# A change to a kernel

A Trainium2 kernel in raw Bass for eight cores. Each change is traced through the code before it is run; then its result is given, and at the end why.

## The inputs

From the reference program:

~~~python
kernel_name = 'mk_recurrent_d2_jaxref_r8_a1a90c'
~~~

The reference program's inputs, by name, type and shape, before any split over the cores:

~~~text
L0_attn_x: float32 [4, 1024, 128]
L0_attn_g1: float32 [128]
L0_attn_b1: float32 [128]
L0_attn_Wqkv_a: float32 [128, 384]
L0_attn_bqkv_a: float32 [384]
L0_attn_Wp_a: float32 [128, 128]
L0_attn_bp_a: float32 [128]
L0_attn_Wqkv_s: float32 [128, 384]
L0_attn_bqkv_s: float32 [384]
L0_attn_Wo_s: float32 [128, 128]
L0_attn_bo_s: float32 [128]
L0_attn_Wo: float32 [128, 128]
L0_attn_bo: float32 [128]
L0_attn_gm: float32 [128]
L0_attn_bm: float32 [128]
L0_attn_W1: float32 [128, 512]
L0_attn_b1m: float32 [512]
L0_attn_W2: float32 [512, 128]
L0_attn_b2m: float32 [128]
L0_ffn_W_fc: float32 [512, 128]
L0_ffn_ln_w: float32 [512]
L0_ffn_ln_b: float32 [512]
L0_ffn_W_proj: float32 [128, 512]
L1_attn_wq: float32 [1024, 128]
L1_attn_wk: float32 [1024, 128]
L1_attn_wv: float32 [1024, 128]
L1_attn_wo: float32 [128, 1024]
L1_ffn_w_gate: float32 [352, 128]
L1_ffn_w_up: float32 [352, 128]
L1_ffn_w_down: float32 [128, 352]
~~~

## The kernel

This version passes the check below. Parts that the changes do not touch are left out, as marked.

~~~python
from contextlib import ExitStack
import numpy as np
import concourse.bass as bass
from concourse import mybir
F32 = mybir.dt.float32
F32R = mybir.dt.float32r
BF16 = mybir.dt.bfloat16
I32 = mybir.dt.int32
ALU = mybir.AluOpType
ACT = mybir.ActivationFunctionType
X = mybir.AxisListType.X
NB, L, C = 1, 1024, 128
NCORES, NSEQ = 8, 4
P = 128
T = L // P
H0, E0 = 16, 8
GH = 4
HH = 2 * GH
# ... lines 19 to 21 left out
QB = 16
WIN_SCALE = float(np.float32(1) / np.sqrt(np.float32(E0)))
L1_SCALE = float(E1) ** -0.5
NEG = -1e30
LN_EPS = 1e-5
C_ID, C_KLE, C_JGT, C_BLK, C_CAUS, C_SELA, C_SELB, C_HM, C_HMS, C_H4, C_PICK = (
    0, 128, 256, 384, 512, 768, 896, 1024, 1032, 1040, 1044)
C_N = 1046
W_QKVA, W_QKVS, W_PA, W_OS, W_O, W_1, W_2, W_FC, W_PROJ = 0, 384, 768, 896, 1024, 1152, 1664, 2176, 2688
W_N = 3200
V_G1, V_B1, V_BQA, V_BKA, V_BQS, V_BKS, V_BPA, V_BOS, V_GM, V_BM, V_B1M, V_LNW, V_LNB = (
    0, 1, 2, 3, 4, 5, 6, 7, 8, 9, 10, 14, 18)
V_N = 22
# ... lines 35 to 43 stand in the diff
    + [(f"w1_{f}", "a", (0, 1, 3, 2)[f]) for f in range(FB)] + [("mlp", "v", 0)]
# ... lines 45 to 52 left out
    def __init__(self, sem, per_seq, before=0):
        self.sem, self.per_seq, self.before = sem, per_seq, before
    def __call__(self, b, count):
        return self.sem, b * self.per_seq + (self.before + count)
TQ = T // 2
# ... lines 58 to 63 left out
NPAIR = H1 // 2
# ... lines 65 to 72 left out
def ring_order():
    uses = [("k", 0, 0), ("k", 0, 1), ("q", 0)]
    for i in range(NPAIR + 2):
        p, r, more = i - 1, i - 2, i + 1 < NPAIR
        pair = 0 <= p < NPAIR
# ... lines 78 to 86 left out
        uses += [("t", p, 0, 1)] if pair else []
        uses += [("v", m) for m in range(4, V_AHEAD)] if i == 0 else []
        uses += [("t", p, 4, 1), ("t", p, 4, 0), ("t", p, 3, 1)] if pair else []
# ... lines 90 to 95 stand in the diff
T_ORDER = ((0, 1, 2, 4, 3), (1, 2, 0, 4, 3))
HALF = TQ // 2 * FI
WN = 2 * 3 * P + FI
FP4_STEPS = 18
def program(nc, x, head_w, wv_t, wo_t, wtab, vtab, rtab, ctab, w_gate, w_up, w_down, out):
    with ExitStack() as ctx:
        def sb(name, shape, dt=F32):
            return ctx.enter_context(nc.sbuf_tensor(name, shape, dt))
        def sem(name):
            return ctx.enter_context(nc.semaphore(name))
        def sig(name, per_seq, before=0):
            return Signal(sem(name), per_seq, before)
        cst = sb("cst", [P, C_N])
        vec = sb("vec", [P, V_N])
        row = sb("row", [P, R_N])
        ident = cst[:, C_ID:C_ID + P]
        hmask = cst[:, C_HM:C_HM + HH]
        hmask_s = cst[:, C_HMS:C_HMS + HH]
        gmask = cst[:, C_H4:C_H4 + GH]
        ident_b = sb("ident_b", [P, P], BF16)
        causal_b = sb("causal_b", [P, 2 * P], BF16)
# ... lines 117 to 123 stand in the diff
        bsum = sb("bsum", [P, 1])
# ... lines 125 to 131 left out
        tmp = sb("tmp", [P, T, C])
        st = sb("st", [P, 8, T])
        hst = sb("hst", [P, 5, T])
        xnT = sb("xnT", [P, L])
        xaT = sb("xaT", [P, L])
        wdT = xaT[:, TQ * P:TQ * P + 3 * P].rearrange("p (k n) -> p k n", k=3)
        sumT = sb("sumT", [P, L])
# ... lines 139 to 141 left out
        xc = sumT[:, :].rearrange("p (t c) -> p t c", t=T)
# ... lines 143 to 159 stand in the diff
        nm1 = sb("nm1", [P, 2, 2, TQ])
# ... lines 161 to 166 left out
        with ExitStack() as layer0:
            def sb0(name, shape, dt=F32):
                return layer0.enter_context(nc.sbuf_tensor(name, shape, dt))
# ... lines 170 to 190 stand in the diff
            kT_hi, kT_lo = ([sb1(f"kT_{part}{k}", [P, L], F32R) for k in range(2)] for part in ("hi", "lo"))
            qT_hi, qT_lo = ([sb1(f"qT_{part}{k}", [P, TQ * P], F32R) for k in range(2)] for part in ("hi", "lo"))
# ... lines 193 to 213 left out
        pair = [ctx.enter_context(nc.psum_tensor(f"pair{i}", [P, 2, 512], F32)) for i in range(4)]
# ... lines 215 to 218 left out
        def jflat(name):
            return flat(JOBS[JOB[name]][2])
        def jtiles(name):
            return tiles(JOBS[JOB[name]][2])
        def bank(n):
            return pair[n // 2][:, n % 2, :]
        vec_in = sem("vec_in")
        cst_in = sem("cst_in")
        qkv_in = sem("qkv_in")
        row_in = sem("row_in")
        wts_in = sem("wts_in")
        wstage_in = sem("ffn_weights_in")
        tern_ready = sem("ternary_ready")
# ... lines 232 to 234 left out
        hw_in = sem("hw_in")
        stored = sig("stored", 16)
        pool_const = sem("pool_const")
        filled = sig("filled", len(JOBS))
        by_v = sig("drained_by_vector", sum(e == "v" for _, e, _ in JOBS))
        by_a = sig("drained_by_scalar", sum(e == "a" for _, e, _ in JOBS))
        v_own = sem("v_own")
        stat_in = sig("stat_in", 5)
        rstd_out = sig("rstd_out", 5)
# ... lines 244 to 264 stand in the diff
        lin_pv = sig("lin_pv", 32)
        lin_out = sig("lin_out", T)
        fc_full = sig("fc_filled", T)
# ... lines 268 to 307 left out
        set_v = sem("setup_v")
        set_a = sem("setup_a")
        ready = sem("result_ready")
        block = ctx.enter_context(nc.Block())
# ... lines 312 to 317 stand in the diff
        def ring_bank(*use):
            return bank(RING_BANKS[RING_AT[use] % 3])
# ... lines 320 to 340 left out
        def v_ready(eng, p):
            tiles_done = (p // 4 + 1) * T
            eng.wait_ge(v_by_a, tiles_done // 2)
            eng.wait_ge(v_by_v, tiles_done // 2)
        @block.sync
        def _(sp):
            sp.dma_start(xs[:, :, :], x.rearrange("(t p) c -> p t c", p=P)).then_inc(x_in.sem, 16)
            sp.dma_start(wts[:, W_PA:W_N], wtab[:, W_PA:W_N]).then_inc(wts_in, 16)
# ... lines 349 to 358 stand in the diff
                sp.dma_start(wnat[:, k, 0:2, :], w[0:2 * P, :].rearrange("(t p) c -> p t c", p=P)).then_inc(wstage_in, 16)
                sp.dma_start(wnat[0:FI - 2 * P, k, 2, :], w[2 * P:FI, :]).then_inc(wstage_in, 16)
            sp.dma_start(xn[:, 6:8, :].rearrange("p t c -> p (t c)"), w_down[:, 0:2 * P]).then_inc(wstage_in, 16)
            sp.dma_start(wdn_rest[:, :], w_down[:, 2 * P:FI]).then_inc(wstage_in, 16)
            sp.wait_ge(ready, 1)
            sp.dma_start(out.rearrange("(t p) c -> p t c", p=P), xdq).then_inc(stored.sem, 16)
            sp.wait_ge(*stored(0, 16))
        @block.gpsimd
        def _(pool):
# ... lines 368 to 382 stand in the diff
                pool.tensor_scalar(above, m, half[:, k:k + 1], None, ALU.is_gt).then_inc(tern_own, 1)
                pool.tensor_scalar(below, m, half[:, 2 + k:3 + k], None, ALU.is_lt).then_inc(tern_own, 1)
# ... lines 385 to 401 stand in the diff
                    if n == 0:
                        pool.wait_ge(*feat(b, 2))
                    if n >= 3:
                        pool.wait_ge(*lin_a(b, 4 * (n - 2)))
# ... lines 406 to 419 stand in the diff
                pick = [cst[:, C_PICK + k:C_PICK + k + 1] for k in range(2)]
# ... lines 421 to 476 left out
        def _(act):
            act.dma_start(vec[:, :], vtab).then_inc(vec_in, 16)
            act.dma_start(cst[:, :], ctab).then_inc(cst_in, 16)
            act.dma_start(wts[:, 0:W_PA], wtab[:, 0:W_PA]).then_inc(qkv_in, 16)
            act.dma_start(row[:, :], rtab.partition_broadcast(P)).then_inc(row_in, 16)
            act.wait_ge(cst_in, 16)
            act.wait_ge(vec_in, 16)
# ... lines 484 to 493 stand in the diff
                full("xaT")
                act.activation(xaT[:, :], jflat("xaT"), ACT.Identity, bias=vec[:, V_B1:V_B1 + 1],
                               scale=vec[:, V_G1:V_G1 + 1]).then_inc(by_a.sem, 1)
                def features(job, neg_part, pos_part, bias, minus_bias, scale):
                    full(job)
                    act.activation(neg_part[:, :], jflat(job), ACT.Relu, bias=minus_bias, scale=-scale)\
                       .then_inc(feat_neg.sem, 1)
# ... lines 501 to 534 stand in the diff
                    act.wait_ge(*fc_full(b, t + 1))
                    act.activation(hid[:, t, :], bank(4 + t % 2), ACT.Gelu, accum_out=hst[:, 0, t:t + 1])\
                       .then_inc(fc_gelu.sem, 1)
                act.wait_ge(*hid_mean(b, 1))
                for t in range(T):
                    ins = act.activation(h_sq[t], hid[:, t, :], ACT.Square, bias=hst[:, 1, t:t + 1],
                                         accum_out=hst[:, 2, t:t + 1])
# ... lines 542 to 548 left out
                act.activation(sumT[:, :], jflat("sumT"), ACT.Identity, bias=bsum[:, 0:1]).then_inc(by_a.sem, 1)
# ... lines 550 to 682 left out
        def _(dve):
            own = [0]
            def bc(ap, n):
                return ap.unsqueeze(2).broadcast_to([P, ap.shape[1], n])
            def bcm(ap, n):
                return ap.unsqueeze(1).broadcast_to([P, n, ap.shape[1]])
# ... lines 689 to 721 left out
            def scale_xn(link, b):
# ... lines 723 to 726 left out
                dve.tensor_scalar(st[:, 4, :], st[:, 7, :], LN_EPS, None, ALU.add).then_inc(stat_in.sem, 1)
            def scale_xa(b):
                dve.wait_ge(*rstd_out(b, 2))
                dve.wait_ge(*xn_ready(b, 1))
                dve.tensor_tensor(xa[:, :, :], xn[:, :, :], bc(st[:, 5, :], C), ALU.mult).then_inc(xn_ready.sem, 1)
            dve.wait_ge(*x_in(0, 16))
            center(slink, 0, 0, xs[:, :, :])
            scale_xn(slink, 0)
# ... lines 735 to 743 stand in the diff
            dve.tensor_tensor(bsum[:, :], vec[:, V_BPA:V_BPA + 1], vec[:, V_BOS:V_BOS + 1], ALU.add).then_inc(set_v, 1)
            dve.wait_ge(set_pe, 1)
            slink(dve.tensor_scalar(half[:, 0:2], bank(7)[:, 0:2], 1.0 / (FF * C), 1e-6, ALU.mult, ALU.add))
            slink(dve.tensor_scalar(half[:, 2:4], half[:, 0:2], -0.5, None, ALU.mult))
            slink(dve.tensor_scalar(half[:, 0:2], half[:, 0:2], 0.5, None, ALU.mult))
            dve.sem_inc(set_v, 3)
            setup_steps = own[0]
            for b in range(NB):
                own[0] = 0
                def link(ins):
                    own[0] += 1
                    ins.then_inc(v_own, 1)
# ... lines 756 to 842 stand in the diff
                        dve.wait_ge(*lin_pv(b, 4 * (s // 4) - 4))
                    dve.tensor_tensor(am[s % 8][:, :, :], bank(s % 4).rearrange("p (j r) -> p j r", j=GH),
                                      bcm(cst[:, C_KLE:C_KLE + P], GH), ALU.mult).then_inc(lin_am.sem, 1)
                def lin_extract(n):
                    at = slice(n * P, (n + 1) * P)
# ... lines 848 to 855 left out
                dve.tensor_scalar(z1[:, :], jflat("den"), 1e-6, None, ALU.add).then_inc(by_v.sem, 1)
# ... lines 857 to 1011 left out
                dve.tensor_tensor(xdq, tmp[:, 0:TQ, :], resid, ALU.add).then_inc(ready, 1)
        @block.tensor
        def _(pe):
# ... lines 1015 to 1021 stand in the diff
                def begin(name):
                    k = before_on_pair(JOB[name])
                    if k is not None:
                        drained(pe, b, JOBS[k][0])
                def end(ins):
                    ins.then_inc(filled.sem, 1)
# ... lines 1028 to 1032 left out
                def wide(name, lhsT, rhs):
                    begin(name)
                    for a in range(2):
                        ins = mm(jflat(name)[:, a * 512:(a + 1) * 512], lhsT, rhs[:, a * 512:(a + 1) * 512])
                    end(ins)
                pe.wait_ge(*xn_ready(b, 2))
# ... lines 1039 to 1051 stand in the diff
                        for a, w in enumerate((W_QKVA, W_QKVS)):
                            at = (t % 4) * 2 * C + a * C
# ... lines 1054 to 1120 stand in the diff
                for n in range(T + 1):
                    if n < T:
# ... lines 1123 to 1125 left out
                        for g in range(4):
                            rows = slice(32 * g, 32 * g + 32)
# ... lines 1128 to 1388 left out
    hw = qk.reshape(2, H1 // 2, 2, E1, C).transpose(0, 3, 1, 2, 4).reshape(P, H1 // 2, 2, C)
# ... lines 1390 to 1404 left out
        tri, full = (f > p) * np.float32(NEG), np.full((P, P), np.float32(NEG))
# ... lines 1406 to 1426 left out
~~~

## The check

Each version is built for the chip and then run in the instruction-level simulator with its race detector on. The run must end, and the outputs must be finite and agree with the reference within bounds. A version can fail by a data race, a semaphore race, a deadlock, NaN or inf, wrong values, a read of memory that it has not written, or a refusal by the build. The simulator fills memory that was never written with NaN and refuses most reads of bytes that still belong to an earlier tile.

## Change 1, to the kernel above

~~~diff
--- before.py
+++ after.py
@@ -35,9 +35,11 @@
 R_BV, R_BO, R_B2 = 0, 256, 384
 R_N = 512
 JOBS = (
-    [("xaT", "a", 0), ("ks", "a", 1), ("qa", "a", 2), ("ka", "v", 3), ("qs", "a", 1), ("xnT", "v", 0),
-     ("v0", "v", 2), ("v1", "v", 3),
-     ("ktok", "a", 2), ("kv", "v", 3),
+    [("xaT", "a", 0), ("ka", "v", 1), ("qa", "v", 2), ("ks", "a", 3)]
+    + [(f"KT{t}", "av"[t % 2], t) for t in range(4)]
+    + [("qs", "a", 0)]
+    + [(f"QT{t}", "av"[t % 2], (t + 1) % 4) for t in range(4)]
+    + [("xnT", "v", 1), ("v0", "v", 3), ("v1", "v", 2),
      ("den", "v", 2), ("inter", "a", 3),
      ("sumT", "a", 0), ("fT_0", "a", 1), ("mixed", "v", 2), ("fT_1", "a", 3), ("fT_2", "a", 0), ("fT_3", "a", 1),
      ("ffn", "a", 3), ("hT", "a", 2)]
@@ -90,6 +92,7 @@
         uses += [("v", m) for m in v_tiles_of(i)]
         uses += [("x", name) for name in X_AT.get(i, ())]
     return uses
+VPAD = 24 + 32 * H0
 RING = ring_order()
 RING_AT = {use: at for at, use in enumerate(RING)}
 RING_BANKS = (4, 5, 7)
@@ -117,7 +120,7 @@
         sel = [cst[:, C_SELA:C_SELA + P], cst[:, C_SELB:C_SELB + P]]
         neg = sb("neg", [P, P])
         mhalf = sb("mhalf", [P, T])
-        bqa_m = sb("bqa_m", [P, HH])
+        bqa_s = sb("bqa_s", [P, 1])
         bqs_s = sb("bqs_s", [P, 1])
         bqs_neg = sb("bqs_neg", [P, 1])
         bks_neg = sb("bks_neg", [P, 1])
@@ -143,17 +146,25 @@
         wnat = xn[:, 0:2 * 3, :].rearrange("p (k t) c -> p k t c", k=2)
         wdn_rest = sb("wdn_rest", [P, FI - 2 * P])
         wstage = ((xn[:, :, :].rearrange("p t c -> p (t c)"), slice(0, T * C)), (wdn_rest[:, :], slice(T * C, WN)))
+        with ExitStack() as splits:
+            qa_hi, qa_lo, ka_hi, ka_lo = (splits.enter_context(nc.sbuf_tensor(name, [P, L], F32R))
+                                          for name in ("qa_hi", "qa_lo", "ka_hi", "ka_lo"))
         probs = sb("probs", [P, 12 * 512])
         quarter = [probs[:, k * 512:(k + 1) * 512].rearrange("p (j r) -> p j r", j=GH) for k in range(12)]
-        pr, ext = quarter[0:3] + quarter[11:12], quarter[10]
+        ext = quarter[10]
         am = quarter[0:8]
-        ptc, ptp = quarter[3:5] + quarter[7:8], quarter[5:7] + quarter[8:9]
+        pr = quarter[0:3]
+        whole = quarter[3:9]
+        sum_flat = sumT[:, :].rearrange("p (k j r) -> p k j r", k=2, j=GH)
+        own_p = quarter[9:12] + [sum_flat[:, k, :, :] for k in range(2)]
         nmx = sb("nmx", [P, 4, GH])
-        den = sb("den", [P, 4, GH])
-        rdn = sb("rdn", [P, 4, GH])
+        den = sb("den", [P, 2, H0])
+        rdn = sb("rdn", [P, H0])
+        rdT_w = sb("rdT_w", [P, P])
         red = sb("red", [P, P])
-        poke = sb("poke", [P, 4])
         red2 = sb("red2", [P, P])
+        with ExitStack() as selectors:
+            pick_rep = selectors.enter_context(nc.sbuf_tensor("pick_rep", [P, 4, 4, P], F32R))
         hw = sb("hw", [P, H1 // 2, 2, C])
         wv = sb("wv", [P, H1 * E1])
         wo = sb("wo", [P, NPAIR, C])
@@ -170,21 +181,24 @@
             wts = sb0("wts", [P, W_N])
             wfc = wts[:, W_FC:W_FC + FF]
             wproj = wts[:, W_PROJ:W_PROJ + FF].rearrange("p (f n) -> p f n", f=FB)
+            with ExitStack() as window:
+                KT, QT = ([window.enter_context(nc.sbuf_tensor(f"{name}{t}", [P, L], F32R)) for t in range(4)]
+                          for name in ("KT", "QT"))
             big = sb0("big", [P, 8 * L])
             big0, big1 = big[:, 0:4 * L], big[:, 4 * L:8 * L]
-            qam = big[:, :].rearrange("p (n j r) -> p n j r", n=T, j=HH)
             h1T = big0[:, :].rearrange("p (f r) -> p f r", f=FB)
             hid = big0[:, :].rearrange("p (t n) -> p t n", t=T)
             hidT = big1[:, :].rearrange("p (f r) -> p f r", f=FB)
             h_sq = [big1[:, t * 512:(t + 1) * 512] for t in range(T)]
             work = sb0("work", [P, 10 * L])
-            kaT, qf, kf, z0, z1, z2, z3, interT, ktok_, state_ = (work[:, k * L:(k + 1) * L] for k in range(10))
+            rdenT, qf, kf, z0, z1, z2, z3, interT, ktok_, state_ = (work[:, k * L:(k + 1) * L] for k in range(10))
             ktok, state = (w.rearrange("p (t c) -> p t c", t=T) for w in (ktok_, state_))
             val = sb0("val", [P, T, 2 * C])
-            rdenT = kaT
             winT = sb0("winT", [P, L])
             linT = sb0("linT", [P, L])
-            vdiff = interT.rearrange("p (t c) -> p t c", t=T)
+            v_pad = sb0("v_pad", [P, 3, VPAD])
+            vd_pad = sb0("vd_pad", [P, 2, VPAD])
+            own_p = own_p + [linT[:, 0:GH * P].rearrange("p (j r) -> p j r", j=GH)]
         if True:
             def sb1(name, shape, dt=F32):
                 return ctx.enter_context(nc.sbuf_tensor(name, shape, dt))
@@ -244,21 +258,32 @@
         xn_ready = sig("xn_ready", 5)
         feat_neg = sig("feat_neg", 2)
         feat_exp = sig("feat_exp", 2)
-        feat = sig("features", 3)
-        state_step = sig("state_step", T - 2)
+        feat = sig("features", 2)
+        den_in = sig("denominator_products", 1)
+        state_step = sig("state_step", T - 1)
         win_scores = sig("win_scores", 32)
         win_max = sig("win_max", 32)
         win_exp = sig("win_exp", 32)
-        win_rden = sig("win_rden", 32)
-        win_norm = sig("win_norm", 32)
+        win_rden = sig("win_rden", T)
+        win_rd = sig("win_rden_transposed", T)
+        win_rdT = sig("win_rdenT_ready", T)
         win_tr = sig("win_tr", 32)
-        win_pt = sig("win_pt", 32)
-        win_pc = sig("win_pc", 32)
-        masked_q = sig("masked_q", 1)
+        win_w_a = sig("win_probsT_by_scalar", 16)
+        win_w_v = sig("win_probsT_by_vector", 16)
+        win_own = sig("win_own_masked", 32)
+        v_padded = sig("v_padded", 2 * T - 1)
+        kv_out = sig("kv_products", 2)
+        kv_full = sig("kv_filled", 2)
+        ktok_full = sig("ktok_filled", 2)
+        ktok_out = sig("ktok_ready", 2)
+        scan_out = sig("key_sums", 1)
+        split_hi = sig("split_hi", 2)
+        zero_reps = sem("selectors_zeroed")
+        reps = sem("selectors_ready")
+        wq_scaled = sem("wq_scaled")
         xb_ready = sig("xb_ready", 1)
-        vdiff_ready = sig("vdiff_ready", 1)
         qfm_ready = sig("qfm_ready", T)
-        win_pv = sig("win_pv", 32)
+        win_pv = sig("win_pv", T)
         win_out = sig("win_out", T)
         lin_a = sig("lin_a", 32)
         lin_am = sig("lin_am", 32)
@@ -312,6 +337,13 @@
         def drained(eng, b, name):
             k = JOB[name]
             eng.wait_ge(*(by_v if JOBS[k][1] == "v" else by_a)(b, drained_count(k)))
+        def win_ready(eng, u):
+            eng.wait_ge(*(win_w_v if u % 2 else win_w_a)(0, u // 2 + 1))
+        def pad_window(ap, h):
+            at = 24 + 32 * h - 8 * (h % GH)
+            return ap[:, at:at + 32]
+        def pad_heads(ap):
+            return ap[:, 24:24 + 32 * H0].rearrange("p (h z) -> p h z", z=32)[:, :, 0:E0]
         def scores_of(j, h):
             at = 512 if j == 0 else 0
             return flat(h)[:, at:at + WIDTH[j]]
@@ -349,10 +381,11 @@
             sp.wait_ge(x_in.sem, 16)
             sp.wait_ge(wts_in, 16)
             sp.wait_ge(row_in, 16)
-            sp.dma_start(hw[:, :, :, :], head_w).then_inc(hw_in, 16)
             sp.dma_start(wv[:, :], wv_t).then_inc(hw_in, 16)
             for k in range(2):
                 sp.dma_start(wo[k * E1:(k + 1) * E1, :, :], wo_t[:, k * NPAIR:(k + 1) * NPAIR, :]).then_inc(hw_in, 16)
+            drained(sp, 0, "QT3")
+            sp.dma_start(hw[:, :, :, :], head_w).then_inc(hw_in, 16)
             sp.wait_ge(xb_ready.sem, 1)
             drained(sp, 0, "xnT")
             for k, w in enumerate((w_gate, w_up)):
@@ -368,15 +401,19 @@
             pool.memset(mhalf[:, :], -0.5).then_inc(pool_const, 1)
             pool.memset(ones[:, :], 1.0).then_inc(pool_const, 1)
             pool.memset(neg[:, :], NEG).then_inc(pool_const, 1)
-            pool.wait_ge(pool_const, 3)
+            pool.memset(pick_rep[:, :, :, :].bitcast(F32), 0.0).then_inc(zero_reps, 1)
+            pool.memset(v_pad[:, :, :], 0.0).then_inc(pool_const, 1)
+            pool.memset(vd_pad[:, :, :], 0.0).then_inc(pool_const, 1)
+            pool.wait_ge(pool_const, 5)
             def rstd(b, k, dst, src):
                 pool.wait_ge(*stat_in(b, k + 1))
                 pool.tensor_tensor(dst, src, mhalf[:, :], ALU.pow).then_inc(rstd_out.sem, 1)
-            def first_norms(b):
-                rstd(b, 0, st[:, 3, :], st[:, 2, :])
-                rstd(b, 1, st[:, 5, :], st[:, 4, :])
-            first_norms(0)
-            pool.wait_ge(set_v, 15)
+            rstd(0, 0, st[:, 3, :], st[:, 2, :])
+            pool.wait_ge(qkv_in, 16)
+            wq = wts[:, W_QKVA:W_QKVA + C]
+            pool.tensor_scalar(wq, wq, WIN_SCALE, 0.0, ALU.mult, ALU.add).then_inc(wq_scaled, 1)
+            rstd(0, 1, st[:, 5, :], st[:, 4, :])
+            pool.wait_ge(set_v, 8)
             for k, w in enumerate((W_FC, W_PROJ)):
                 m = wts[:, w:w + FF]
                 above, below = ((linT, sumT)[k][:, n * FF:(n + 1) * FF] for n in range(2))
@@ -385,17 +422,6 @@
                 pool.wait_ge(tern_own, 2 * (k + 1))
                 pool.tensor_tensor(m, above, below, ALU.subtract).then_inc(tern_ready, 1)
             for b in range(NB):
-                steps = [0]
-                def step(ins):
-                    steps[0] += 1
-                    ins.then_inc(p_own.sem, 1)
-                def link(ins):
-                    step(ins)
-                    pool.wait_ge(*p_own(b, steps[0]))
-                drained(pool, b, "v1")
-                pool.wait_ge(row_in, 16)
-                pool.tensor_tensor(vdiff[:, 1:T, :], val[:, 1:T, 0:C], val[:, 0:T - 1, 0:C], ALU.subtract)\
-                    .then_inc(vdiff_ready.sem, 1)
                 pool.tensor_tensor(xa[:, :, :], xn[:, :, :], row[:, R_BO:R_BO + C].unsqueeze(1)
                                    .broadcast_to([P, T, C]), ALU.add).then_inc(xb_ready.sem, 1)
                 def mask_queries(n):
@@ -406,14 +432,43 @@
                     pool.tensor_tensor(qfm[n % 3], qf[:, n * P:(n + 1) * P].unsqueeze(1).broadcast_to([P, GH, P]),
                                        gmask.unsqueeze(2).broadcast_to([P, GH, P]), ALU.mult)\
                         .then_inc(qfm_ready.sem, 1)
-                for s in range(4 * T):
-                    if s in (12, 18, 24):
-                        mask_queries((s - 12) // 6)
-                    pool.wait_ge(*win_rden(b, s + 1))
-                    p = pr[s % 4]
-                    pool.tensor_tensor(p[:, :, :], p[:, :, :],
-                                       rdn[:, s % 4, :].unsqueeze(2).broadcast_to([P, GH, P]),
-                                       ALU.mult).then_inc(win_norm.sem, 1)
+                def pad_values(n):
+                    if n == 0:
+                        drained(pool, b, "v1")
+                    if n >= 2:
+                        pool.wait_ge(*win_pv(b, n - 1))
+                    heads = lambda t: val[:, t, 0:C].rearrange("p (h e) -> p h e", e=E0)
+                    if n:
+                        pool.tensor_tensor(pad_heads(vd_pad[:, n % 2, :]), heads(n), heads(n - 1), ALU.subtract)\
+                            .then_inc(v_padded.sem, 1)
+                    pool.tensor_copy(pad_heads(v_pad[:, n % 3, :]), heads(n)).then_inc(v_padded.sem, 1)
+                def win_mask(u):
+                    win_ready(pool, u)
+                    if u >= 6:
+                        pool.wait_ge(*win_pv(b, (u - 6) // 4 + 1))
+                    pool.tensor_tensor(own_p[u % 6], whole[u % 6],
+                                       cst[:, C_KLE:C_KLE + P].unsqueeze(1).broadcast_to([P, GH, P]), ALU.mult)\
+                        .then_inc(win_own.sem, 1)
+                def state_sums():
+                    pool.wait_ge(*kv_out(b, 2))
+                    pool.tensor_copy(state[:, 1, :], tmp[:, 0, :]).then_inc(state_step.sem, 1)
+                    for n in range(2, T):
+                        pool.wait_ge(*state_step(b, n - 1))
+                        pool.tensor_tensor(state[:, n, :], state[:, n - 1, :], tmp[:, n - 1, :], ALU.add)\
+                            .then_inc(state_step.sem, 1)
+                for n in range(T + 1):
+                    if n < T:
+                        pad_values(n)
+                    for u in range(4 * n - 3, 4 * n + 1):
+                        if 0 <= u < 4 * T:
+                            win_mask(u)
+                    if n in (2, 3, 4):
+                        mask_queries(n - 2)
+                    if n == 5:
+                        pool.wait_ge(*scan_out(b, 1))
+                        pool.tensor_tensor(z2[:, :], z0[:, :], qf[:, :], ALU.mult).then_inc(den_in.sem, 1)
+                    if n == 6:
+                        state_sums()
                 for n in range(3, T):
                     mask_queries(n)
                 rstd(b, 2, hst[:, 4, :], hst[:, 3, :])
@@ -484,10 +539,16 @@
             for dst, src, n in ((ident_b, C_ID, P), (causal_b, C_CAUS, 2 * P)):
                 act.activation(dst[:, :], cst[:, src:src + n], ACT.Copy).then_inc(set_a, 1)
             act.wait_ge(wts_in, 16)
+            id4 = ident.rearrange("p (g t e) -> p t g e", t=4, e=E0)
+            act.wait_ge(zero_reps, 1)
+            for k, reps_of in enumerate(((0, 1), (2, 3), (0, 2), (1, 3))):
+                to = pick_rep[:, k, :, :].rearrange("p t (g r e) -> p t g r e", r=4, e=E0)
+                for rep in reps_of:
+                    act.activation(to[:, :, :, rep, :], id4, ACT.Copy).then_inc(reps, 1)
             for k, w in enumerate((W_FC, W_PROJ)):
                 act.activation(gate[:, 4 * k:4 * k + 4, :].rearrange("p t c -> p (t c)"), wts[:, w:w + FF], ACT.Abs,
                                accum_out=rsum[:, k:k + 1]).then_inc(abs_sums, 1)
-            act.wait_ge(set_v, 12)
+            act.wait_ge(set_v, 5)
             for b in range(NB):
                 def full(name):
                     act.wait_ge(*filled(b, JOB[name] + 1))
@@ -501,34 +562,57 @@
                     act.activation(pos_part[:, :], jflat(job), ACT.Relu, bias=bias, scale=scale).then_inc(by_a.sem, 1)
                     act.wait_ge(*feat_neg(b, 1 if job == "ks" else 2))
                     act.activation(neg_part[:, :], neg_part[:, :], ACT.Exp, scale=-1.0).then_inc(feat_exp.sem, 1)
+                def split_hi_part(name, hi, bias):
+                    full(name)
+                    act.activation(hi[:, :], jflat(name), ACT.Identity, bias=bias).then_inc(split_hi.sem, 1)
+                def copy_rep(name, dst):
+                    full(name)
+                    act.activation(dst[:, :], jflat(name), ACT.Copy).then_inc(by_a.sem, 1)
+                split_hi_part("ka", ka_hi, vec[:, V_BKA:V_BKA + 1])
+                split_hi_part("qa", qa_hi, bqa_s[:, 0:1])
                 features("ks", z2, z3, vec[:, V_BKS:V_BKS + 1], bks_neg[:, 0:1], 1.0)
-                full("qa")
-                for j in range(HH):
-                    ins = act.activation(qam[:, 0:T // 2, j, :], jtiles("qa")[:, 0:T // 2, :], ACT.Identity,
-                                         bias=bqa_m[:, j:j + 1], scale=hmask_s[:, j:j + 1])
-                ins.then_inc(by_a.sem, 1)
+                copy_rep("KT0", KT[0])
+                copy_rep("KT2", KT[2])
                 features("qs", z0, z1, bqs_s[:, 0:1], bqs_neg[:, 0:1], WIN_SCALE)
-                full("ktok")
-                act.activation(ktok[:, :, :], jtiles("ktok"), ACT.Copy).then_inc(by_a.sem, 1)
-                def copy_transposed(s):
-                    act.wait_ge(*win_tr(b, s + 1))
-                    if s >= 3:
-                        act.wait_ge(*win_pv(b, s - 2))
-                    act.activation(ptp[s % 3][:, :, :].rearrange("p j r -> p (j r)"), bank(4 + s % 2), ACT.Copy)\
-                       .then_inc(win_pc.sem, 1)
-                for s in range(4 * T):
-                    if s >= 3:
-                        copy_transposed(s - 3)
-                    act.wait_ge(*win_max(b, s + 1))
-                    if s >= 4:
-                        act.wait_ge(*win_tr(b, s - 3))
-                    S = pair[s % 2][:, :, :].rearrange("p a n -> p (a n)").rearrange("p (j k) -> p j k", j=GH)
+                copy_rep("QT0", QT[0])
+                copy_rep("QT2", QT[2])
+                def win_whole(u):
+                    act.wait_ge(*win_tr(b, u + 1))
+                    if u >= 6:
+                        act.wait_ge(*win_pv(b, (u - 6) // 4 + 1))
+                    act.activation(whole[u % 6].rearrange("p j r -> p (j r)"), bank(6), ACT.Copy).then_inc(win_w_a.sem, 1)
+                def win_exps(u):
+                    act.wait_ge(*win_max(b, u + 1))
+                    if u >= 3:
+                        act.wait_ge(*win_tr(b, u - 2))
+                    S = pair[u % 3][:, :, :].rearrange("p a n -> p (a n)").rearrange("p (j k) -> p j k", j=GH)
                     for j in range(GH):
-                        ins = act.activation(pr[s % 4][:, j, :], S[:, j, P:2 * P], ACT.Exp,
-                                             bias=nmx[:, s % 4, j:j + 1], accum_out=den[:, s % 4, j:j + 1])
+                        h = GH * (u % 4) + j
+                        ins = act.activation(pr[u % 3][:, j, :], S[:, j, P:2 * P], ACT.Exp,
+                                             bias=nmx[:, u % 4, j:j + 1], accum_out=den[:, u // 4 % 2, h:h + 1])
                     ins.then_inc(win_exp.sem, 1)
-                for s in range(4 * T - 3, 4 * T):
-                    copy_transposed(s)
+                def win_rdenT(n):
+                    act.wait_ge(*win_rd(b, n + 1))
+                    if n:
+                        act.wait_ge(*win_out(b, n))
+                    act.activation(rdT_w[:, :], bank(6)[:, 0:P], ACT.Copy).then_inc(win_rdT.sem, 1)
+                for n in range(T + 1):
+                    if n:
+                        win_exps(4 * n - 1)
+                        win_whole(4 * n - 2)
+                    if n < T:
+                        win_exps(4 * n)
+                    if n:
+                        win_rdenT(n - 1)
+                    if n in (2, 3):
+                        act.wait_ge(*ktok_full(b, n - 1))
+                        at = slice(4 * (n - 2), 4 * (n - 1))
+                        act.activation(ktok[:, at, :], bank(6).rearrange("p (t c) -> p t c", t=4), ACT.Copy)\
+                           .then_inc(ktok_out.sem, 1)
+                    if n < T:
+                        win_exps(4 * n + 1)
+                        win_whole(4 * n)
+                        win_exps(4 * n + 2)
                 full("inter")
                 act.activation(interT[:, P:L], jflat("inter")[:, P:L], ACT.Copy).then_inc(by_a.sem, 1)
                 for t in range(T):
@@ -735,9 +819,7 @@
             scale_xa(0)
             dve.wait_ge(cst_in, 16)
             dve.wait_ge(vec_in, 16)
-            for j in range(HH):
-                dve.tensor_tensor(bqa_m[:, j:j + 1], hmask_s[:, j:j + 1], vec[:, V_BQA:V_BQA + 1], ALU.mult)\
-                   .then_inc(set_v, 1)
+            dve.tensor_scalar(bqa_s[:, :], vec[:, V_BQA:V_BQA + 1], WIN_SCALE, None, ALU.mult).then_inc(set_v, 1)
             dve.tensor_scalar(bqs_s[:, :], vec[:, V_BQS:V_BQS + 1], WIN_SCALE, None, ALU.mult).then_inc(set_v, 1)
             dve.tensor_scalar(bqs_neg[:, :], vec[:, V_BQS:V_BQS + 1], -WIN_SCALE, None, ALU.mult).then_inc(set_v, 1)
             dve.tensor_scalar(bks_neg[:, :], vec[:, V_BKS:V_BKS + 1], -1.0, None, ALU.mult).then_inc(set_v, 1)
@@ -756,87 +838,91 @@
                     dve.wait_ge(v_own, setup_steps + own[0])
                 def full(name):
                     dve.wait_ge(*filled(b, JOB[name] + 1))
-                full("qa")
-                for j in range(HH):
-                    ins = dve.tensor_scalar(qam[:, T // 2:T, j, :], jtiles("qa")[:, T // 2:T, :],
-                                            hmask_s[:, j:j + 1], bqa_m[:, j:j + 1], ALU.mult, ALU.add)
-                ins.then_inc(masked_q.sem, 1)
-                full("ka")
-                dve.tensor_scalar(kaT[:, :], jflat("ka"), vec[:, V_BKA:V_BKA + 1], None, ALU.add)\
-                   .then_inc(by_v.sem, 1)
-                for k, (pos_part, ee, ff) in enumerate(((z3, z2, kf), (z1, z0, qf))):
-                    if k:
-                        full("xnT")
-                        dve.tensor_copy(xnT[:, :], jflat("xnT")).then_inc(by_v.sem, 1)
-                    dve.wait_ge(*feat_exp(b, k + 1))
+                def split_lo_part(k, name, lo, hi, bias):
+                    dve.wait_ge(*split_hi(b, k))
+                    dve.scalar_tensor_tensor(lo[:, :], jflat(name), bias, hi[:, :], ALU.add, ALU.subtract)\
+                       .then_inc(by_v.sem, 1)
+                def copy_rep(name, dst):
+                    full(name)
+                    dve.tensor_copy(dst[:, :], jflat(name)).then_inc(by_v.sem, 1)
+                def feature(k, pos_part, ee, ff):
+                    dve.wait_ge(*feat_exp(b, k))
                     dve.scalar_tensor_tensor(ff[:, :], ee[:, :], 0.0001, pos_part[:, :], ALU.add, ALU.add)\
                        .then_inc(feat.sem, 1)
+                split_lo_part(1, "ka", ka_lo, ka_hi, vec[:, V_BKA:V_BKA + 1])
+                split_lo_part(2, "qa", qa_lo, qa_hi, bqa_s[:, 0:1])
+                copy_rep("KT1", KT[1])
+                copy_rep("KT3", KT[3])
+                feature(1, z3, z2, kf)
+                copy_rep("QT1", QT[1])
+                copy_rep("QT3", QT[3])
+                full("xnT")
+                dve.tensor_copy(xnT[:, :], jflat("xnT")).then_inc(by_v.sem, 1)
+                feature(2, z1, z0, qf)
                 dve.wait_ge(row_in, 16)
                 for k in range(2):
                     full(f"v{k}")
                     dve.tensor_tensor(val[:, 4 * k:4 * k + 4, :],
                                       jflat(f"v{k}").rearrange("p (t n) -> p t n", n=2 * C),
                                       bcm(row[:, R_BV:R_BV + 2 * C], 4), ALU.add).then_inc(by_v.sem, 1)
-                def beside_window(s):
-                    if s == 4:
-                        full("kv")
-                        dve.tensor_tensor(tmp[:, 0:T - 1, :], jtiles("kv")[:, 0:T - 1, :],
-                                          bcm(cst[:, C_BLK:C_BLK + P], T - 1), ALU.mult).then_inc(by_v.sem, 1)
-                    if s == 5:
-                        drained(dve, b, "kv")
-                        link(dve.tensor_copy(state[:, 1, :], tmp[:, 0, :]))
-                    n = s - 4
-                    if 2 <= n < T:
-                        if n > 2:
-                            dve.wait_ge(*state_step(b, n - 2))
-                        dve.tensor_tensor(state[:, n, :], state[:, n - 1, :], tmp[:, n - 1, :], ALU.add)\
-                           .then_inc(state_step.sem, 1)
-                    if s == T + 4:
-                        dve.wait_ge(*feat(b, 2))
-                        link(dve.tensor_tensor_scan(z0[:, :], kf[:, :], kf[:, :], 0.0, ALU.add, ALU.bypass))
-                    if s == T + 5:
-                        dve.tensor_tensor(z2[:, :], z0[:, :], qf[:, :], ALU.mult).then_inc(feat.sem, 1)
-                def scores_there(s):
-                    dve.wait_ge(*win_scores(b, s + 1))
-                def win_front(s):
-                    n = s // 4
-                    S = pair[s % 2][:, :, :].rearrange("p a n -> p (a n)").rearrange("p (j k) -> p j k", j=GH)
-                    if s < 4:
-                        scores_there(s)
-                        own[0] += 1
-                        dve.memset(poke[:, s:s + 1], 0.0).then_inc(v_own, 1)
-                    before = S[:, :, 0:P] if n else bcm(neg[:, :], GH)
-                    link(dve.copy_predicated(S[:, :, P:2 * P], bcm(cst[:, C_JGT:C_JGT + P].bitcast(I32), GH), before))
-                    dve.tensor_reduce(nmx[:, s % 4, :], S[:, :, P:2 * P], X, ALU.max, negate=True)\
+                def win_merge(u):
+                    dve.wait_ge(*win_scores(b, u + 1))
+                    S = pair[u % 3][:, :, :].rearrange("p a n -> p (a n)").rearrange("p (j k) -> p j k", j=GH)
+                    before = S[:, :, 0:P] if u >= 4 else bcm(neg[:, :], GH)
+                    own[0] += 1
+                    dve.copy_predicated(S[:, :, P:2 * P], bcm(cst[:, C_JGT:C_JGT + P].bitcast(I32), GH), before)\
+                       .then_inc(v_own, 1)
+                    return own[0]
+                def win_maxima(u, merged):
+                    dve.wait_ge(v_own, setup_steps + merged)
+                    S = pair[u % 3][:, :, :].rearrange("p a n -> p (a n)").rearrange("p (j k) -> p j k", j=GH)
+                    dve.tensor_reduce(nmx[:, u % 4, :], S[:, :, P:2 * P], X, ALU.max, negate=True)\
                        .then_inc(win_max.sem, 1)
-                def win_recip(s):
-                    dve.wait_ge(*win_exp(b, s + 1))
-                    dve.reciprocal(rdn[:, s % 4, :], den[:, s % 4, :]).then_inc(win_rden.sem, 1)
-                def win_mask(s):
-                    dve.wait_ge(*win_pc(b, s + 1))
-                    if s >= 3:
-                        dve.wait_ge(*win_pv(b, s - 2))
-                    if s + 4 < 4 * T:
-                        scores_there(s + 4)
-                    dve.tensor_tensor(ptc[s % 3][:, :, :], ptp[s % 3][:, :, :], bcm(cst[:, C_KLE:C_KLE + P], GH),
-                                      ALU.mult).then_inc(win_pt.sem, 1)
+                def win_whole(u):
+                    dve.wait_ge(*win_tr(b, u + 1))
+                    if u >= 6:
+                        dve.wait_ge(*win_pv(b, (u - 6) // 4 + 1))
+                    dve.tensor_copy(whole[u % 6].rearrange("p j r -> p (j r)"), bank(6)).then_inc(win_w_v.sem, 1)
+                def win_recip(n):
+                    dve.wait_ge(*win_exp(b, 4 * n + 4))
+                    link(dve.reciprocal(rdn[:, :], den[:, n % 2, :]))
+                    dve.tensor_copy(red[:, :].rearrange("p (h e) -> p h e", e=E0), bc(rdn[:, :], E0)).then_inc(win_rden.sem, 1)
+                def win_norm(n):
+                    dve.wait_ge(*win_pv(b, n + 1))
+                    dve.wait_ge(*win_rdT(b, n + 1))
+                    dve.tensor_tensor(winT[:, n * P:(n + 1) * P], bank(7)[:, 0:P], rdT_w[:, :], ALU.mult)\
+                       .then_inc(win_out.sem, 1)
+                def kv_evac(k):
+                    dve.wait_ge(*kv_full(b, k + 1))
+                    m = 4 - k
+                    dve.tensor_tensor(tmp[:, 4 * k:4 * k + m, :], bank(6)[:, 0:m * P].rearrange("p (t c) -> p t c", t=m),
+                                      bcm(cst[:, C_BLK:C_BLK + P], m), ALU.mult).then_inc(kv_out.sem, 1)
+                for n in range(T + 1):
+                    if n >= 1:
+                        win_whole(4 * n - 3)
+                    if n < T:
+                        win_maxima(4 * n, win_merge(4 * n))
+                    if n:
+                        win_recip(n - 1)
+                    if n < T:
+                        merged = win_merge(4 * n + 1)
+                    if n:
+                        win_whole(4 * n - 1)
+                    if n in (4, 5):
+                        kv_evac(n - 4)
+                    if n < T:
+                        win_maxima(4 * n + 1, merged)
+                        win_maxima(4 * n + 2, win_merge(4 * n + 2))
+                        win_maxima(4 * n + 3, win_merge(4 * n + 3))
+                    if n:
+                        win_norm(n - 1)
+                    if n == 4:
+                        dve.tensor_tensor_scan(z0[:, :], kf[:, :], kf[:, :], 0.0, ALU.add, ALU.bypass)\
+                           .then_inc(scan_out.sem, 1)
                 def pick(n):
                     link(dve.tensor_tensor(ext[:, :, :], bank(6 + n % 2).rearrange("p (j r) -> p j r", j=GH),
                                            bc(gmask, P), ALU.mult))
                     return ext[:, :, :].rearrange("p j r -> p r j")
-                def win_extract(n):
-                    dve.wait_ge(*win_pv(b, 4 * n + 4))
-                    dve.tensor_reduce(winT[:, n * P:(n + 1) * P], pick(n), X, ALU.add).then_inc(win_out.sem, 1)
-                for s in range(4 * T + 6):
-                    if 4 <= s < 4 * T + 4:
-                        win_mask(s - 4)
-                    if s < 4 * T:
-                        win_front(s)
-                    if 1 <= s <= 4 * T:
-                        win_recip(s - 1)
-                    if s >= 9 and s % 4 == 1:
-                        win_extract(s // 4 - 2)
-                    beside_window(s)
                 def lin_evac(s):
                     dve.wait_ge(*lin_a(b, s + 1))
                     if s >= 8:
@@ -1015,7 +1101,7 @@
             def mm(o, lhsT, rhs, start=True, stop=True, **kw):
                 return pe.matmul(o, lhsT, rhs, start=start, stop=stop, **kw)
             pe.wait_ge(cst_in, 16)
-            pe.wait_ge(pool_const, 3)
+            pe.wait_ge(pool_const, 5)
             pe.wait_ge(abs_sums, 2)
             mm(bank(7)[:, 0:2], ones[:, :], rsum[:, :]).then_inc(set_pe, 1)
             for b in range(NB):
@@ -1039,13 +1125,27 @@
                 transpose_tiles("xaT", xa)
                 drained(pe, b, "xaT")
                 pe.wait_ge(qkv_in, 16)
+                def replicate(name, t, k, hi, lo):
+                    begin(name)
+                    for a in range(2):
+                        at = slice(a * 512, (a + 1) * 512)
+                        mm(jflat(name)[:, at], pick_rep[:, k, t, :], hi[:, at], stop=False)
+                        ins = mm(jflat(name)[:, at], pick_rep[:, k + 1, t, :], lo[:, at], start=False)
+                    end(ins)
+                wide("ka", wts[:, W_QKVA + C:W_QKVA + 2 * C], xaT)
+                pe.wait_ge(wq_scaled, 1)
+                wide("qa", wts[:, W_QKVA:W_QKVA + C], xaT)
+                pe.wait_ge(set_v, 8)
                 wide("ks", wts[:, W_QKVS + C:W_QKVS + 2 * C], xaT)
-                wide("qa", wts[:, W_QKVA:W_QKVA + C], xaT)
-                pe.wait_ge(set_v, 15)
-                wide("ka", wts[:, W_QKVA + C:W_QKVA + 2 * C], xaT)
+                pe.wait_ge(reps, 8)
+                drained(pe, b, "ka")
+                for t in range(4):
+                    replicate(f"KT{t}", t, 2, ka_hi, ka_lo)
                 wide("qs", wts[:, W_QKVS:W_QKVS + C], xaT)
+                drained(pe, b, "qa")
+                for t in range(4):
+                    replicate(f"QT{t}", t, 0, qa_hi, qa_lo)
                 transpose_tiles("xnT", xn)
-                pe.wait_ge(*masked_q(b, 1))
                 for k in range(2):
                     begin(f"v{k}")
                     for t in range(4 * k, 4 * k + 4):
@@ -1054,67 +1154,91 @@
                             ins = mm(jflat(f"v{k}")[:, at:at + C], xaT[:, t * P:(t + 1) * P],
                                      wts[:, w + 2 * C:w + 3 * C])
                     end(ins)
-                def chunk_products(s):
-                    if s == 0:
-                        begin("ktok")
+                def win_qk(u):
+                    n, g = u // 4, u % 4
+                    if u < 3:
+                        drained(pe, b, ("QT3", "xnT", "v1")[u])
+                        if u == 0:
+                            drained(pe, b, "QT2")
+                    else:
+                        pe.wait_ge(*win_exp(b, u - 2))
+                    S = pair[u % 3][:, :, :].rearrange("p a n -> p (a n)").rearrange("p (j k) -> p j k", j=GH)
+                    lo = (n - 1) * P if n else 0
+                    rows = slice(32 * g, 32 * g + 32)
+                    for j in range(GH):
+                        ins = mm(S[:, j, (0 if n else P):2 * P], QT[j][rows, n * P:(n + 1) * P], KT[j][rows, lo:(n + 1) * P])
+                    ins.then_inc(win_scores.sem, 1)
+                def win_transpose(u):
+                    pe.wait_ge(*win_exp(b, u + 1))
+                    n = u // 4
+                    if u == 0:
+                        drained(pe, b, "v0")
+                    elif u % 4 == 0 and n in (2, 3):
+                        pe.wait_ge(*ktok_out(b, n - 1))
+                    elif u % 4 == 0 and n in (4, 5):
+                        pe.wait_ge(*kv_out(b, n - 3))
+                    elif u % 4 == 0:
+                        pe.wait_ge(*win_rdT(b, n))
+                    else:
+                        win_ready(pe, u - 1)
+                    for j in range(GH):
+                        ins = pe.transpose(bank(6)[:, j * P:(j + 1) * P], pr[u % 3][:, j, :], ident)
+                    ins.then_inc(win_tr.sem, 1)
+                def win_transpose_rden(n):
+                    pe.wait_ge(*win_rden(b, n + 1))
+                    win_ready(pe, 4 * n + 3)
+                    pe.transpose(bank(6)[:, 0:P], red[:, :], ident).then_inc(win_rd.sem, 1)
+                def win_values(n):
+                    pe.wait_ge(*win_own(b, 4 * n + 4))
+                    pe.wait_ge(*v_padded(b, 2 * n + 1))
+                    if n:
+                        pe.wait_ge(*win_out(b, n))
+                    parts = ((vd_pad[:, n % 2, :], own_p), (v_pad[:, (n - 1) % 3, :], whole)) if n else ((v_pad[:, 0, :], own_p),)
+                    for j in range(GH):
+                        for k, (v, p) in enumerate(parts):
+                            for g in range(4):
+                                ins = mm(bank(7)[32 * g:32 * g + 32, 0:P], pad_window(v, GH * g + j),
+                                         p[(4 * n + g) % 6][:, j, :], start=(j == 0 and k == 0),
+                                         stop=(j == GH - 1 and k == len(parts) - 1), skip_group_check=True)
+                    ins.then_inc(win_pv.sem, 1)
+                def key_products(n):
+                    pe.wait_ge(*win_rdT(b, n))
+                    if n in (2, 3):
                         pe.wait_ge(*feat(b, 1))
-                        for t in range(T):
-                            ins = pe.transpose(jtiles("ktok")[:, t, :], kf[:, t * P:(t + 1) * P], ident)
-                        end(ins)
-                    if s == 2:
-                        begin("kv")
-                        drained(pe, b, "ktok")
-                        for n in range(T - 1):
-                            ins = mm(jtiles("kv")[:, n, :], ktok[:, n, :], val[:, n, C:2 * C])
-                        end(ins)
-                for s in range(4 * T + 5):
-                    if s < 2:
-                        drained(pe, b, ("xnT", "qs")[s])
-                    if s == 5:
-                        drained(pe, b, "kv")
-                    if s < 4 * T:
-                        n, g = s // 4, s % 4
-                        rows, j0 = slice(64 * (g // 2), 64 * (g // 2) + 64), GH * (g % 2)
-                        if s >= 2:
-                            pe.wait_ge(*win_exp(b, s - 1))
-                        S = pair[s % 2][:, :, :].rearrange("p a n -> p (a n)").rearrange("p (j k) -> p j k", j=GH)
-                        lo = (n - 1) * P if n else 0
-                        for j in range(GH):
-                            ins = mm(S[:, j, (0 if n else P):2 * P], qam[rows, n, j0 + j, :], kaT[rows, lo:(n + 1) * P])
-                        ins.then_inc(win_scores.sem, 1)
-                    chunk_products(s)
-                    t = s - 3
-                    if 0 <= t < 4 * T:
-                        pe.wait_ge(*win_norm(b, t + 1))
-                        if t >= 2:
-                            pe.wait_ge(*win_pc(b, t - 1))
-                        for j in range(GH):
-                            ins = pe.transpose(bank(4 + t % 2)[:, j * P:(j + 1) * P], pr[t % 4][:, j, :], ident)
-                        ins.then_inc(win_tr.sem, 1)
-                    u = s - 5
-                    if 0 <= u < 4 * T:
-                        n, g = u // 4, u % 4
-                        pe.wait_ge(*win_pt(b, u + 1))
-                        if u == 4:
-                            pe.wait_ge(*vdiff_ready(b, 1))
-                        if g == 0 and n >= 2:
-                            pe.wait_ge(*win_out(b, n - 1))
-                        o = bank(6 + n % 2)[32 * g:32 * g + 32, :]
-                        ch = slice(32 * g, 32 * g + 32)
-                        own_part = ptc[u % 3][:, :, :].rearrange("p j r -> p (j r)")
-                        whole = ptp[u % 3][:, :, :].rearrange("p j r -> p (j r)")
-                        if n:
-                            mm(o, vdiff[:, n, ch], own_part, stop=False)
-                            ins = mm(o, val[:, n - 1, ch], whole, start=False)
-                        else:
-                            ins = mm(o, val[:, n, ch], own_part)
-                        ins.then_inc(win_pv.sem, 1)
-                pe.wait_ge(*feat(b, 3))
+                        for t in range(4 * (n - 2), 4 * (n - 1)):
+                            ins = pe.transpose(bank(6)[:, t % 4 * P:(t % 4 + 1) * P], kf[:, t * P:(t + 1) * P], ident)
+                        ins.then_inc(ktok_full.sem, 1)
+                    else:
+                        pe.wait_ge(*ktok_out(b, 2))
+                        for t in range(4 * (n - 4), min(T - 1, 4 * (n - 3))):
+                            ins = mm(bank(6)[:, t % 4 * P:(t % 4 + 1) * P], ktok[:, t, :], val[:, t, C:2 * C])
+                        ins.then_inc(kv_full.sem, 1)
+                for n in range(T + 1):
+                    if n < T:
+                        win_qk(4 * n)
+                        win_qk(4 * n + 1)
+                    if n:
+                        win_transpose(4 * n - 2)
+                    if n < T:
+                        win_qk(4 * n + 2)
+                    if n:
+                        win_transpose(4 * n - 1)
+                        win_transpose_rden(n - 1)
+                    if n in (2, 3, 4, 5):
+                        key_products(n)
+                    if n < T:
+                        win_qk(4 * n + 3)
+                        win_transpose(4 * n)
+                    if n:
+                        win_values(n - 1)
+                    if n < T:
+                        win_transpose(4 * n + 1)
+                pe.wait_ge(*den_in(b, 1))
                 pe.wait_ge(*win_exp(b, 4 * T))
                 wide("den", cst[:, C_BLK:C_BLK + P], z2)
                 pe.wait_ge(*win_out(b, T))
                 begin("inter")
-                pe.wait_ge(*state_step(b, T - 2))
+                pe.wait_ge(*state_step(b, T - 1))
                 for n in range(1, T):
                     ins = mm(jtiles("inter")[:, n, :], state[:, n, :], qf[:, n * P:(n + 1) * P])
                 end(ins)
~~~

### Trace

1. The hunks, in order.
- JOBS: ka, qa, ks, KT0-3, qs, QT0-3, xnT, v0 and v1 get new PSUM pairs; ktok and kv leave the table.
- Buffers: qa_hi/qa_lo/ka_hi/ka_lo are freed before `probs`; pick_rep is freed before `hw`; KT/QT are freed before `big`. v_pad, vd_pad, rdT_w and bqa_s are new. own_p takes quarters 9-11, sumT and half of linT.
- Semaphores: new families for the window, key and split work.
- SP: the `hw` load moves behind `drained(sp, 0, "QT3")`.
- Pool: more memsets, `wq` scaled in place, `set_v` 15 becomes 8; the block with `drained(pool, b, "v1")`, `row_in` and vdiff goes; padding, masks and state sums come.
- ACT, DVE, PE: split parts, replication, three score pairs, bank 6 for transposes, bank 7 for values.

2. Job order. PE fills xaT, ka, qa, ks, KT0-3, qs, QT0-3, xnT, v0, v1, which is the table's order. ACT drains xaT, ks, KT0, KT2, qs, QT0, QT2. DVE drains ka, qa, KT1, KT3, QT1, QT3, xnT, v0, v1. Both match their subsequences, so `drained_count` stays meaningful. KT1 overwrites pair 1 only after `begin` sees ka drained, and ka's drain itself waits on `split_hi`.

3. `set_v`. DVE now gives bqa_s, bqs_s, bqs_neg, bks_neg and bsum, which is 5, and `dve.sem_inc(set_v, 3)` makes 8. ACT waits 5; PE and Pool wait 8. PE's bank 7 statistic is read before ks takes pair 3, because `pe.wait_ge(set_v, 8)` precedes `wide("ks", ...)`.

4. Replication. `reps` reaches 4*2 = 8. Q rows become [hi, hi, lo, lo] and K rows [hi, lo, hi, lo], so a 32-row contraction gives all four products. KT[t] rows 32g..32g+31 belong to head 4g+t, which agrees with `h = GH * (u % 4) + j`. The selectors die with QT3, after which SP loads `hw`.

5. Window slots. exp(u) waits `win_tr(b, u - 2)` from u = 3, freeing pr[u%3]; qk(u) waits `win_exp(b, u - 2)`, freeing pair u%3. whole[u%6] at u = 6 waits pv 1, at u = 10 waits pv 2, at u = 31 waits pv 7, and slot 25 (window 6) is then read. The pad index for h=15, j=3 is 24+480-24 = 480, ending at 512 of 536. These hold.

6. Does the bank 6 sequence lock? For n=1 PE runs qk4, qk5, tr2 (needs DVE whole 1), qk6, tr3 (needs ACT whole 2), rden 0, qk7, tr4 (needs `win_rdT` 1), values 0, tr5. ACT reaches exp3, whole2, exp4, rdenT 0 in time; DVE reaches whole1, max4, recip 0, merge5, whole3. For n=4, key_products waits rdT 4 and ktok_out 2, then tr16 waits kv_out 1, given by `kv_evac(0)`. At n=8, tr30, tr31, rden 7 and values 7 have their 32 masks. No cycle appears.

7. The scan lost its `feat` wait on DVE. `kv_evac(0)` waits `kv_full`, which follows ktok, which follows PE's `feat(b, 1)`; kf is therefore complete. The two masked denominators go to Pool through `scan_out`. No gap there.

8. Now the removed Pool block and its waits: `drained(pool, b, "v1")` and `pool.wait_ge(row_in, 16)`. The next line stays: `pool.tensor_tensor(xa[:, :, :], xn[:, :, :], row[:, R_BO:R_BO + C]...)`. It overwrites xa and reads row. Who now orders these?

9. The Pool lines between the memsets and that write are all printed. Its waits are pool_const 5, stat_in 1 and 2, qkv_in 16, set_v 8 and the tern_own counts. `drained(pool, b, "v1")` now sits in pad_values(0), which Pool issues after the xa write.

10. Readers of xa: PE's `transpose_tiles("xaT", xa)`, behind `xn_ready(b, 2)`. Could set_v 8 imply that those transposes ended? DVE raises it after `dve.wait_ge(set_pe, 1)`, and set_pe comes from `mm(bank(7)[:, 0:2], ones[:, :], rsum[:, :])`, which PE issues before the loop with the transposes. Thus set_v 8 proves only that the earlier matmul finished. Nothing else Pool waits on derives from xaT being filled or drained: stat_in comes from DVE's normalisation, qkv_in from a DMA, tern_own from Pool itself. Pool may therefore write `xn + bo` over xa while PE still reads it. The engines are independent and meet only through semaphores, as the Trainium skill's architecture page states, so the ternary work standing in between is delay, not order.

11. Row has the same gap. It is written by `act.dma_start(row[:, :], ...).then_inc(row_in, 16)`. Chains into Pool were checked: the printed DVE lines before set_v 8 wait x_in, rstd_out, xn_ready, cst_in, vec_in and set_pe; ACT before abs_sums waits cst_in, vec_in, wts_in and zero_reps; PE before set_pe waits cst_in, pool_const and abs_sums. DVE's own row_in wait comes after setup. The bodies of center and part of scale_xn are left out; no other printed line puts row_in upstream. Nor does qkv_in 16, from the DMA issued just before on the same queue, vouch for row: the Trainium skill's DMA page says that completion is not FIFO per issuing engine, and row is the later one anyway.

12. Remaining places. The SP load into xn waits xb_ready and `drained(sp, 0, "xnT")`, so xn's readers are covered. Pool's masks into sumT and linT follow its own subtracts and the window waits. `hw_in` waits are left out and give no finding. All new vector operands use at most one PSUM tensor, and Pool touches only SBUF.

13. Weighing: the arithmetic, slots and wait graph hold, but the removed waits leave the xa overwrite unordered against PE's transposes, and the row read unordered against its DMA. The missing xa order exists on every schedule, so a race detector should report it whether or not the bytes happen to come out right. Wrong values or a NaN from row would need an unlucky timing and rank behind. The forecast is a data race, most likely on xa or row at Pool's xa write.

Verdict before the run: it fails with a data race (chance of passing: 5 in 100).

### Result

The version failed with a data race.

~~~text
RaceCondition: Single-core race (core 0)
READ(row) without proper synchronization with prior op WRITE(row) that updates row_in to 16, but this READ only waited on row_in >= 0. The prior op is SDMA packets on HWDGE queue of Activation (qActDynamicHW) engines 0,1,2,3,4,5,6,7,8,9,10,11,12,13,14,15 (#3 on engine 0).
Prior Instruction I-411 : ACT DMACopy out=[dt.float32@row_set:[[512, 128], [1, 512]]] in=[dt.float32@rtab_set:[[0, 128], [1, 512]]] queue=qActDynamicHW mode=Copy oob_is_err=True cce_op=AluOpType.bypass single_packet=False ant_dge_precooked=True  update:S[row_in]+=16
Current Instruction I-97 :  PL TensorTensor out=[dt.float32@xa_set:[[1024, 128], [1, 1024]]] in=[dt.float32@xn_set:[[1024, 128], [1, 1024]], dt.float32@row_set+256:[[512, 128], [0, 8], [1, 128]]] op=AluOpType.add  update:S[xb_ready]++1
~~~

## Trying a fix

Step 11 found it: I-97 is Pool's xa write reading row+256, I-411 the load that raises row_in to 16. Step 10's xa overwrite is the same slip. Pool needs row_in 16 and xaT's drain, which follows the transposes reading xa, ahead of this write.

~~~diff
--- before.py
+++ after.py
@@ -423,4 +423,6 @@
                 pool.tensor_tensor(m, above, below, ALU.subtract).then_inc(tern_ready, 1)
             for b in range(NB):
+                drained(pool, b, "xaT")
+                pool.wait_ge(row_in, 16)
                 pool.tensor_tensor(xa[:, :, :], xn[:, :, :], row[:, R_BO:R_BO + C].unsqueeze(1)
                                    .broadcast_to([P, T, C]), ALU.add).then_inc(xb_ready.sem, 1)
~~~

row_in 16 covers the whole load of row. ACT drains xaT only after PE fills it, so the by_a wait for 1 puts the overwrite behind every transpose of xa. No cycle arises: those transposes need rstd_out 2 and ACT's drain needs set_v 5, both supplied without anything Pool issues after this write. No count or buffer changes. The remaining risk is a second fault hidden by the first, perhaps in the overlaid buffers or the left-out hw_in waits. Chance of passing: 80 in 100.

The patched version failed with a data race.

~~~text
RaceCondition: Single-core race (core 0)
WRITE(sumT) without proper synchronization with prior op READ(sumT) which is Pool instruction #20, but this WRITE is only synchronized with Pool instructions through #19.
Prior Instruction I-96 :  PL TensorTensor wait:S[ternary_own]>=4 out=[dt.float32@wts_set+2688:[[3200, 128], [1, 512]]] in=[dt.float32@sumT_set:[[1024, 128], [1, 512]], dt.float32@sumT_set+512:[[1024, 128], [1, 512]]] op=AluOpType.subtract  update:S[ternary_ready]++1
Current Instruction I-111 :  PL TensorTensor wait:S[win_probsT_by_vector]>=2 out=[dt.float32@sumT_set:[[1024, 128], [1, 512]]] in=[dt.float32@probs_set+3072:[[6144, 128], [1, 512]], dt.float32@cst_set+128:[[1046, 128], [0, 4], [1, 128]]] op=AluOpType.mult  update:S[win_own_masked]++1
~~~

### A second try, on top of the first

The row race is gone, and a Pool fault that it hid now shows. Prior I-96 is Pool's #20, the W_PROJ subtract. It waits for tern_own 4, reads both halves of sumT and raises tern_ready. Current I-111 waits for win_w_v 2, so it is win_mask(3): own_p[3] is sumT's first 512 columns, a slot that the change added. Pool has seen its own work only through #19, the comparison that tern_own 4 counted; nothing tells it that #20 finished reading. The same slip stands at win_mask(4), on sumT's second half, and at win_mask(5), on linT, which the W_FC subtract reads. A repair has to order all three masks after both subtracts. Each subtract raises tern_ready by one, so a single Pool wait for 2 behind the ternary loop covers them.

~~~diff
--- before.py
+++ after.py
@@ -423,4 +423,5 @@
                 pool.tensor_tensor(m, above, below, ALU.subtract).then_inc(tern_ready, 1)
             for b in range(NB):
+                pool.wait_ge(tern_ready, 2)
                 drained(pool, b, "xaT")
                 pool.wait_ge(row_in, 16)
~~~

Both counted increments are issued by Pool before the wait, so it cannot lock, and it brings Pool's knowledge through #20. Later rewrites of own_p slots wait for win_pv, which follows win_own; v_pad, vd_pad, rdn, red and nmx also recur behind chains from their readers. The scan's overwrite of z0 follows feat 2 through the masks and win_pv. A fault in left-out lines, such as a partial hw_in wait or another overlay, remains the risk. Chance of passing: 77 in 100.

The patched version passed the check.

The pass confirms the three waits together; none was tested alone, and the patched version was not run on a chip. The patch cures the reported faults. "The same slip stands at ... `win_mask(5)`" is false: the W_FC subtract is Pool's #17, and Pool had seen through #19. Only `win_mask(3)` and `win_mask(4)` lacked order, so the second repair did not have "to order all three masks after both subtracts": those two, after the W_PROJ subtract, would do. Waiting inside `win_mask` would spare the xa write the wait for the subtracts.

## Why change 1 failed

The deciding rule is on the Trainium skill's DMA page: a DMA's data has landed only once its full count of 16 has arrived, and completion is not FIFO per issuing engine. Before the change `pool.wait_ge(row_in, 16)` gave that order for row, and `drained(pool, b, "v1")` covered PE's transposes of xa. The xa race itself was never reported.

The second fault has its own rule: the check takes a Pool instruction as finished only where a wait or an explicit drain shows it. The Trainium skill's GPSIMD page says that consecutive Pool instructions are not a barrier between the cores, but that each core finishes its share of one before it starts the next. The subtract and the masks all cover the 128 partitions from partition 0, so each core writes only where it did its own reading, and that hazard of two different cores does not arise here. The `tern_ready` wait is thus needed by the check, and nothing printed shows that a chip needs it; the `row_in` wait is needed on both. `tern_own` counts the comparisons, and only `tern_ready` counts the subtracts. Before the change the Pool code put no window masks into sumT.

For row a chip is exposed too: nothing makes Pool wait for the row DMA, though its delay from the ternary work may hide it. Not run.

The trace in hindsight. The forecast was right. Steps 8 and 11 decided it: the removed `row_in` wait and the check that no other wait carries it. The result settles the doubt over the left-out bodies of center and scale_xn. Step 10's xa race is in no message, but the patched version adds a wait for it.

Four statements are false. Step 1 gives qa a new PSUM pair; it keeps pair 2, and only its draining engine changes. Step 13 says that the slots and the wait graph hold; the check found a sumT slot of own_p, own_p[3], without order. Step 12: "Pool's masks into sumT and linT follow its own subtracts and the window waits". For sumT they do not: own_p[3] and own_p[4] lie there, Pool waits for tern_own 4 before the last subtract, and no Pool line of the failing version waits for that subtract to finish before `win_mask(3)`. The mask into linT was covered, since the W_FC subtract comes before the last two of the comparisons that tern_own 4 counts. The patched version adds `pool.wait_ge(tern_ready, 2)`. Step 7 speaks of "two masked denominators" that go to Pool; only one unmasked product is made there, `z2` from `z0` and `qf` behind `scan_out`, and its finding of no gap stands. Step 12 left the `hw_in` waits open as not printed.

To carry over. When a change removes a block from one engine's stream, list every wait in it and, for the instruction that follows, find which remaining wait orders each buffer it reads or overwrites; a count from an earlier DMA on the same queue does not stand in for one. When it gives a buffer a new use, look for what shows its last reader finished; as here between two Pool instructions, the check can ask for a wait even on the same engine.
